# DLRM forward pass: embedding lookup, pairwise interaction and three-layer network

A Trainium2 kernel in raw Bass, and a series of changes to it. Each change is traced through the code, then its result is given.

Of the five engine programs, the tensor, scalar and vector ones walk one list, `order`, over four batch tiles of 128 samples, and the sync and gpsimd ones issue the transfers; explicit semaphores order all five. Embedding rows arrive either by indirect DMA into `rows` and a tensor-engine transpose into `ps_turn`, or, for the tables in `picked` (the last two only in tiles 2 and 3), by one-hot matmuls of a `high` and a `low` half into the first two slots of a `ps_mlp` bank; both paths end in `turned`. `interact` multiplies four samples at a time into `ps_pairs`, and the scalar and vector engines each copy half of the result into `pairs`. Layers 1 to 3 accumulate in the two `ps_mlp` banks, which they share with the picks. Reuse of each PSUM bank is ordered by copy counts such as `picked_act`, `pairs_dve` and `y_ready`, on which the tensor engine waits.

## The inputs

The reference program's inputs, by name, type and shape:

~~~text
r_dense_features: float32 [512, 128]
ids: int32 [512, 26]
tbl_0: float32 [12500, 128]
tbl_1: float32 [1250, 128]
tbl_2: float32 [125000, 128]
tbl_3: float32 [1250, 128]
tbl_4: float32 [12500, 128]
tbl_5: float32 [12500, 128]
tbl_6: float32 [1000, 128]
tbl_7: float32 [1250, 128]
tbl_8: float32 [1250, 128]
tbl_9: float32 [1250, 128]
tbl_10: float32 [12500, 128]
tbl_11: float32 [1250, 128]
tbl_12: float32 [1000, 128]
tbl_13: float32 [1000, 128]
tbl_14: float32 [1250, 128]
tbl_15: float32 [12500, 128]
tbl_16: float32 [1250, 128]
tbl_17: float32 [1000, 128]
tbl_18: float32 [12500, 128]
tbl_19: float32 [1250, 128]
tbl_20: float32 [1000, 128]
tbl_21: float32 [1250, 128]
tbl_22: float32 [1000, 128]
tbl_23: float32 [1250, 128]
tbl_24: float32 [1000, 128]
tbl_25: float32 [12500, 128]
W_top1: float32 [607, 512]
b_top1: float32 [512]
W_top2: float32 [512, 256]
b_top2: float32 [256]
W_top3: float32 [256, 1]
~~~

## The kernel

This version passes the check below.

~~~python
from contextlib import ExitStack
import concourse.bass as bass
from concourse import mybir
P = 128
ALU = mybir.AluOpType
ACT = mybir.ActivationFunctionType
F32 = mybir.dt.float32
F32R = mybir.dt.float32r
I32 = mybir.dt.int32
Q = 4
QP = P // Q
LINE = 4
SAMPLES = 4
SLOT = P
PARTS = 4
CHUNKS = 8
DVE_CHUNKS = (3, 6)
PICKED = (5, 7)
SPREAD = 4
RAW = 2
def dlrm_tower(nc, dense, ids, ids_by_table, tables, W1, b1, W2, b2, W3, out):
    B, D = dense.shape
    F = len(tables)
    N = F + 1
    H1 = W1.shape[1]
    H2 = W2.shape[1]
    TILES = B // P
    M1, M2 = H1 // P, H2 // P
    GROUPS = P // SAMPLES // PARTS
    HB = P // PARTS
    fit = [f for f in range(F) if tables[f].shape[0] <= CHUNKS * P and tables[f].shape[0] % CHUNKS == 0]
    A0, A = PICKED
    picked = fit[-A0:] + fit[-A:-A0]
    K = tables[picked[0]].shape[0] // CHUNKS
    assert all(tables[f].shape[0] == K * CHUNKS for f in picked)
    gathered_tables = [[f for f in range(F) if f not in picked[:n]] for n in PICKED]
    lines = []
    for t in range(TILES):
        features = [0] + [1 + f for f in gathered_tables[t * 2 // TILES]]
        lines += [(t, features[i:i + LINE]) for i in range(0, len(features), LINE)]
    def lines_of(tiles):
        return sum(t < tiles for t, _ in lines)
    COPIES = 2
    AT = COPIES
    COLS = N - 1
    T4 = (COLS - COPIES) // Q
    assert D == P and N + COPIES <= QP and T4 * Q == COLS - COPIES
    assert W1.shape[0] == 2 * D + N * (N - 1) // 2
    def first_pair_row(j):
        return D + j * N - j * (j + 1) // 2
    def runs(features):
        found, i = [], 0
        while i < len(features):
            step = features[i + 1] - features[i] if i + 1 < len(features) else 1
            n = 1
            while i + n < len(features) and features[i + n] == features[i] + n * step:
                n += 1
            if n == 2 and step > 1 and i + 2 < len(features):
                n, step = 1, 1
            found.append((i, features[i], step, n))
            i += n
        return found
    HALF = B // 2
    picks = [(0, a) for a in range(A0)] + [(1, a) for a in range(A)]
    splits = {i: a for i, (h, a) in enumerate(picks) if h == 0 or a >= A0}
    EARLY = A0 + 2
    def first_phase():
        line = 0
        for i in range(EARLY):
            yield "pick", i
            if i in (0, 1, 3, 4):
                yield "turn", line
                line += 1
        while line < lines_of(1):
            yield "turn", line
            line += 1
    def later_phases():
        line, pick = lines_of(1), EARLY
        for t in range(TILES):
            parts = [("interact", PARTS * t + i) for i in range(PARTS)]
            before = [("layer3", t - 1)] if t else []
            after = [("layer3", t)] if t == TILES - 1 else []
            work = [parts[0], *before, "pick", "turn", parts[1], "pick", parts[2], "pick", "turn", parts[3],
                    "turn", ("layer1_low", t), "turn", ("layer1_high", t), "turn", "turn", ("layer2", t), *after]
            for w in work:
                if w == "pick":
                    if pick < len(picks) and (t > 0 or pick not in splits):
                        yield "pick", pick
                        pick += 1
                elif w == "turn":
                    if line < min(lines_of(t + 2), len(lines)):
                        yield "turn", line
                        line += 1
                else:
                    yield w
            assert line == min(lines_of(t + 2), len(lines))
    order = [*first_phase(), *later_phases()]
    def before(what, work):
        return sum(w == what for w, _ in order[:order.index(work)])
    pick_copied_by = ["dve" if i % 2 == 0 else "act" for i in range(len(picks))]
    with ExitStack() as ctx:
        def sb(name, shape, dt=F32):
            return ctx.enter_context(nc.sbuf_tensor(name, shape, dt))
        def psum(name, shape):
            return ctx.enter_context(nc.psum_tensor(name, shape, F32))
        def sem(name):
            return ctx.enter_context(nc.semaphore(name))
        ids_sb = sb("ids_sb", [P, TILES, F], I32)
        ids_spread = sb("ids_spread", [P, SPREAD, HALF], I32)
        dense_sb = sb("dense_sb", [P, TILES, D])
        rows = sb("rows", [P, 2, F - A0, D])
        raw = sb("raw", [K, RAW, CHUNKS, D])
        high = sb("high", [K, A, CHUNKS, D], F32R)
        low = sb("low", [K, A, CHUNKS, D], F32R)
        onehot = sb("onehot", [K, 2, CHUNKS, HALF], F32R)
        row_of = sb("row_of", [K, CHUNKS])
        minus_row_of = sb("minus_row_of", [K, CHUNKS])
        turned = sb("turned", [P, TILES, P, QP])
        pairs = sb("pairs", [P, T4, P])
        ident = sb("ident", [P, P])
        zeros = sb("zeros", [P, H1])
        w_pairs = sb("w_pairs", [P, T4, H1])
        w_dense = sb("w_dense", [P, 2, H1])
        w2 = sb("w2", [P, M1, H2])
        w3 = sb("w3", [P, M2])
        bias1 = sb("bias1", [P, M1])
        bias2 = sb("bias2", [P, M2])
        h1 = sb("h1", [P, M1, P])
        h2 = sb("h2", [P, M2, P])
        y = sb("y", [1, B])
        ps_turn = [psum(f"ps_turn{i}", [P, LINE, P]) for i in range(2)]
        ps_pairs = [psum(f"ps_pairs{i}", [P, GROUPS, SLOT]) for i in range(2)]
        ps_mlp = [psum(f"ps_mlp{i}", [P, LINE, P]) for i in range(2)]
        ps_picked = [ps[:, 0:HALF // P, :] for ps in ps_mlp]
        ids0_loaded = sem("ids0_loaded")
        ids_loaded = sem("ids_loaded")
        dense_loaded = sem("dense_loaded")
        ident_zeroed = sem("ident_zeroed")
        constants_ready = sem("constants_ready")
        zeros_ready = sem("zeros_ready")
        gathered = [sem(f"gathered_{k}") for k in range(len(lines))]
        raw_loaded = [sem(f"raw_loaded_{i}") for i in range(RAW)]
        w_pairs_zeroed = sem("w_pairs_zeroed")
        w_pairs_loaded = sem("w_pairs_loaded")
        w_dense_loaded = sem("w_dense_loaded")
        w_dense_summed = sem("w_dense_summed")
        w2_loaded = sem("w2_loaded")
        small_loaded = sem("small_loaded")
        pads_zeroed = sem("pads_zeroed")
        ids_ready = [sem(f"ids_ready_{i}") for i in range(SPREAD)]
        high_ready = sem("high_ready")
        low_ready = sem("low_ready")
        onehot_dve = sem("onehot_dve")
        distance_act = sem("distance_act")
        onehot_act = sem("onehot_act")
        picked_ps = sem("picked_ps")
        picked_act = sem("picked_act")
        picked_dve = sem("picked_dve")
        turned_ps = sem("turned_ps")
        turned_sb = sem("turned_sb")
        pairs_ps = sem("pairs_ps")
        step0_act = sem("step0_act")
        step0_dve = sem("step0_dve")
        pairs_act = sem("pairs_act")
        pairs_dve = sem("pairs_dve")
        h1_ps = sem("h1_ps")
        h1_act = sem("h1_act")
        h1_dve = sem("h1_dve")
        h2_ps = sem("h2_ps")
        h2_act = sem("h2_act")
        h2_dve = sem("h2_dve")
        y_ps = sem("y_ps")
        y_ready = sem("y_ready")
        y_stored = sem("y_stored")
        def wait_picks(eng, n):
            for who, copied in (("act", picked_act), ("dve", picked_dve)):
                if who in pick_copied_by[:n]:
                    eng.wait_ge(copied, pick_copied_by[:n].count(who))
        def copy_turned(copy, k):
            t, features = lines[k]
            for i, f, step, n in runs(features):
                last = copy(turned[:, t, :, AT + f:AT + f + step * (n - 1) + 1:step],
                            ps_turn[k % 2][:, i:i + n, :].rearrange("d n b -> d b n"))
            for c in range(COPIES):
                f = N - COPIES + c
                if f in features:
                    last = copy(turned[:, t, :, c], ps_turn[k % 2][:, features.index(f), :])
            return last
        def copy_picked(copy, i):
            h, a = picks[i]
            f = 1 + picked[a]
            tiles = slice(h * HALF // P, (h + 1) * HALF // P)
            last = copy(turned[:, tiles, :, AT + f], ps_picked[i % 2])
            if f >= N - COPIES:
                last = copy(turned[:, tiles, :, f - (N - COPIES)], ps_picked[i % 2])
            return last
        def copy_pairs(copy, u, s, q):
            c = s * COLS + q
            b0 = u % PARTS * HB + s
            return copy(pairs[QP * q:QP * q + QP, :, b0:b0 + SAMPLES * (GROUPS - 1) + 1:SAMPLES]
                        .rearrange("i t g -> i g t"),
                        ps_pairs[u % 2][QP * s:QP * s + QP, :, c:c + Q * (T4 - 1) + 1:Q])
        def copy_last_pairs(copy, u, s):
            c = s * COLS + COLS - COPIES
            b0 = u % PARTS * HB + s
            return copy(pairs[0:COPIES, 0:COPIES, b0:b0 + SAMPLES * (GROUPS - 1) + 1:SAMPLES]
                        .rearrange("i t g -> i g t"),
                        ps_pairs[u % 2][QP * s:QP * s + COPIES, :, c:c + COPIES])
        block = ctx.enter_context(nc.Block())
        @block.sync
        def _(sp):
            def spread_ids(i):
                if i >= SPREAD:
                    sp.wait_ge(onehot_dve, 2 * (i - SPREAD + 1))
                    sp.wait_ge(distance_act, i - SPREAD + 1)
                h, a = picks[i]
                f = picked[a]
                sp.dma_start(ids_spread[:, i % SPREAD, :],
                             ids_by_table[f:f + 1, h * HALF:(h + 1) * HALF].to_broadcast([P, HALF]),
                             ).then_inc(ids_ready[i % SPREAD], 16)
            def load_raw(a):
                if a >= RAW:
                    sp.wait_ge(low_ready, a - RAW + 1)
                whole = K // 16 * 16
                table = tables[picked[a]].rearrange("(p c) d -> p c d", c=CHUNKS)
                for p0, p1 in ((0, whole), (whole, K)):
                    sp.dma_start(raw[p0:p1, a % RAW, :, :], table[p0:p1]).then_inc(raw_loaded[a % RAW], 16)
            sp.dma_start(ids_sb[:, 0, :], ids[0:P, :]).then_inc(ids0_loaded, 16)
            load_raw(0)
            spread_ids(0)
            sp.dma_start(ids_sb[:, 1:TILES, :],
                         ids[P:B, :].rearrange("(t p) f -> p t f", p=P)).then_inc(ids_loaded, 16)
            load_raw(1)
            spread_ids(1)
            sp.dma_start(dense_sb[:, :, :], dense.rearrange("(t p) d -> p t d", p=P)).then_inc(dense_loaded, 16)
            spread_ids(2)
            for a in range(RAW, A0):
                load_raw(a)
                spread_ids(a + 1)
            sp.dma_start(w_dense[:, 0, :], W1[0:D, :]).then_inc(w_dense_loaded, 16)
            sp.dma_start(w_dense[:, 1, :], W1[W1.shape[0] - D:W1.shape[0], :]).then_inc(w_dense_loaded, 16)
            sp.dma_start(w2[:, :, :], W2.rearrange("(k p) n -> p k n", p=P)).then_inc(w2_loaded, 16)
            sp.wait_ge(w_pairs_zeroed, 1)
            for j in range(COLS - COPIES):
                q, t4 = j % Q, j // Q
                r = first_pair_row(j)
                sp.dma_start(w_pairs[QP * q + AT + j + 1:QP * q + AT + N, t4, :],
                             W1[r:r + N - 1 - j, :]).then_inc(w_pairs_loaded, 16)
                if j % 4 == 0 and A0 + 1 + j // 4 < len(picks):
                    spread_ids(A0 + 1 + j // 4)
                    if A0 + j // 4 < A:
                        load_raw(A0 + j // 4)
            for c in range(COPIES):
                r = first_pair_row(COLS - COPIES + c)
                sp.dma_start(w_pairs[c:COPIES, c, :], W1[r:r + COPIES - c, :]).then_inc(w_pairs_loaded, 16)
            with nc.allow_non_contiguous_dma(reason="biases and the last weights, one value per partition"):
                sp.dma_start(bias1[:, :], b1.rearrange("(m p) -> p m", p=P)).then_inc(small_loaded, 16)
                sp.dma_start(bias2[:, :], b2.rearrange("(m p) -> p m", p=P)).then_inc(small_loaded, 16)
                sp.dma_start(w3[:, :], W3.rearrange("(m p) o -> p (m o)", p=P)).then_inc(small_loaded, 16)
            sp.wait_ge(y_ready, TILES)
            sp.dma_start(out.rearrange("b o -> o b"), y[:, :]).then_inc(y_stored, 16)
            sp.wait_ge(y_stored, 16)
        @block.gpsimd
        def _(pool):
            nc.gpsimd.memset(ident[:, :], 0.0).then_inc(ident_zeroed, 1)
            pool.wait_ge(ident_zeroed, 1)
            nc.gpsimd.affine_select(out=ident[:, :], in_=ident[:, :], compare_op=ALU.not_equal, fill=1.0,
                                    base=0, pattern=[[-1, P]], channel_multiplier=1).then_inc(constants_ready, 1)
            nc.gpsimd.iota(row_of[:, :], [[1, CHUNKS]], base=0, channel_multiplier=CHUNKS,
                           allow_small_or_imprecise_dtypes=True).then_inc(constants_ready, 1)
            nc.gpsimd.iota(minus_row_of[:, :], [[-1, CHUNKS]], base=0, channel_multiplier=-CHUNKS,
                           allow_small_or_imprecise_dtypes=True).then_inc(constants_ready, 1)
            for t in range(TILES):
                if t == 0:
                    pool.wait_ge(ids0_loaded, 16)
                if t == 1:
                    pool.wait_ge(ids_loaded, 16)
                if t >= 2:
                    pool.wait_ge(turned_ps, lines_of(t - 1))
                for i, f in enumerate(gathered_tables[t * 2 // TILES]):
                    pool.indirect_dma_start(
                        rows[:, t % 2, i, :], None, tables[f],
                        bass.IndirectOffsetOnAxis(ids_sb[:, t, f:f + 1], 0),
                    ).then_inc(gathered[lines_of(t) + (1 + i) // LINE], 16)
        @block.tensor
        def _(pe):
            def pick(i):
                h, a = picks[i]
                pe.wait_ge(high_ready, a + 1)
                pe.wait_ge(low_ready, a + 1)
                if n_layers := before("layer3", ("pick", i)):
                    pe.wait_ge(y_ready, n_layers)
                if i >= 2:
                    wait_picks(pe, i - 1)
                for c in range(CHUNKS):
                    if c == 0:
                        pe.wait_ge(onehot_dve, 2 * i + 1)
                    elif c == DVE_CHUNKS[0]:
                        pe.wait_ge(onehot_dve, 2 * i + 2)
                    elif c == DVE_CHUNKS[1]:
                        pe.wait_ge(onehot_act, i + 1)
                    for part in (high, low):
                        mm = pe.matmul(ps_picked[i % 2].rearrange("d t b -> d (t b)"), part[:, a, c, :],
                                       onehot[:, i % 2, c, :],
                                       start=(c == 0 and part is high), stop=(c == CHUNKS - 1 and part is low))
                mm.then_inc(picked_ps, 1)
            def turn(k):
                t, features = lines[k]
                if k == 0:
                    pe.wait_ge(constants_ready, 1)
                    pe.wait_ge(dense_loaded, 16)
                pe.wait_ge(gathered[k], 16 * (len(features) - (0 in features)))
                if k >= 2:
                    pe.wait_ge(turned_sb, k - 1)
                for i, f in enumerate(features):
                    src = dense_sb[:, t, :] if f == 0 else rows[:, t % 2, LINE * (k - lines_of(t)) + i - 1, :]
                    mm = pe.transpose(ps_turn[k % 2][:, i, :], src, ident[:, :])
                mm.then_inc(turned_ps, 1)
            def interact(u):
                t, part = divmod(u, PARTS)
                if part == 0:
                    if t == 0:
                        pe.wait_ge(pads_zeroed, 2)
                    if t % (TILES // 2) == 0:
                        wait_picks(pe, len(picks) if t else A0)
                    pe.wait_ge(turned_sb, lines_of(t + 1))
                if u >= 2:
                    pe.wait_ge(pairs_act, u - 1)
                    pe.wait_ge(pairs_dve, u - 1)
                for g in range(GROUPS):
                    b0 = part * HB + SAMPLES * g
                    four = turned[:, t, b0:b0 + SAMPLES, :]
                    mm = pe.matmul(ps_pairs[u % 2][:, g, 0:SAMPLES * COLS], four.rearrange("d s n -> d (s n)"),
                                   four[:, :, AT:AT + COLS], start=True, stop=True)
                mm.then_inc(pairs_ps, 1)
            def layer1_out(m):
                return ps_mlp[m // 2][:, m % 2, :]
            def layer1_low(t):
                if t == 0:
                    pe.wait_ge(w_dense_summed, 1)
                else:
                    pe.wait_ge(y_ready, t)
                wait_picks(pe, before("pick", ("layer1_low", t)))
                for m in range(M1):
                    pe.matmul(layer1_out(m), w_dense[:, 0, m * P:m * P + P], turned[:, t, :, AT],
                              start=(m % 2 == 0), stop=False, skip_group_check=True)
                if t == 0:
                    pe.wait_ge(w_pairs_loaded, 16 * COLS)
                pe.wait_ge(pairs_act, PARTS * (t + 1))
                pe.wait_ge(pairs_dve, PARTS * (t + 1))
                layer1_pairs(range(0, M1 // 2))
            def layer1_pairs(ms):
                for m in ms:
                    for t4 in range(T4):
                        mm = pe.matmul(layer1_out(m), w_pairs[:, t4, m * P:m * P + P], pairs[:, t4, :],
                                       start=False, stop=(t4 == T4 - 1), skip_group_check=True)
                mm.then_inc(h1_ps, 1)
            def layer2(t):
                if t == 0:
                    pe.wait_ge(w2_loaded, 16)
                pe.wait_ge(h1_act, t + 1)
                for m in range(M2):
                    for k in range(M1):
                        if m == 0 and k == M1 // 2:
                            pe.wait_ge(h1_dve, t + 1)
                        mm = pe.matmul(ps_mlp[m][:, 2, :], w2[:, k, m * P:m * P + P], h1[:, k, :],
                                       start=(k == 0), stop=(k == M1 - 1))
                    mm.then_inc(h2_ps, 1)
            def layer3(t):
                if t == 0:
                    pe.wait_ge(small_loaded, 48)
                pe.wait_ge(h2_act, t + 1)
                for k in range(M2):
                    if k == 1:
                        pe.wait_ge(h2_dve, t + 1)
                    mm = pe.matmul(ps_mlp[0][0:1, 3, :], w3[:, k:k + 1], h2[:, k, :],
                                   start=(k == 0), stop=(k == M2 - 1))
                mm.then_inc(y_ps, 1)
            for what, n in order:
                if what == "pick":
                    pick(n)
                elif what == "turn":
                    turn(n)
                elif what == "interact":
                    interact(n)
                elif what == "layer1_low":
                    layer1_low(n)
                elif what == "layer1_high":
                    layer1_pairs(range(M1 // 2, M1))
                elif what == "layer2":
                    layer2(n)
                else:
                    layer3(n)
        @block.scalar
        def _(act):
            def copy(dst, src):
                return nc.scalar.activation(dst, src, ACT.Copy)
            def split_high(a):
                act.wait_ge(raw_loaded[a % RAW], 32 * (a // RAW + 1))
                copy(high[:, a, :, :], raw[:, a % RAW, :, :]).then_inc(high_ready, 1)
            def onehot_rest(i):
                act.wait_ge(ids_ready[i % SPREAD], 16 * (i // SPREAD + 1))
                if i >= 2:
                    act.wait_ge(picked_ps, i - 1)
                for c in range(DVE_CHUNKS[1], CHUNKS):
                    last = nc.scalar.activation(onehot[:, i % 2, c, :], ids_spread[0:K, i % SPREAD, :],
                                                ACT.Abs, bias=minus_row_of[:, c:c + 1])
                last.then_inc(distance_act, 1)
                act.wait_ge(distance_act, i + 1)
                part = onehot[:, i % 2, DVE_CHUNKS[1]:CHUNKS, :]
                nc.scalar.activation(part, part.bitcast(F32), ACT.Relu, bias=1.0, scale=-1.0).then_inc(onehot_act, 1)
            act.wait_ge(zeros_ready, 1)
            copy(w_pairs[:, :, :], zeros[:, :].unsqueeze(1).to_broadcast([P, T4, H1])).then_inc(w_pairs_zeroed, 1)
            act.wait_ge(constants_ready, 3)
            split_high(0)
            split_high(1)
            onehot_rest(0)
            for what, n in order:
                if what == "pick":
                    if n + 2 in splits and n + 2 < A0:
                        split_high(splits[n + 2])
                    if n + 1 < len(picks):
                        onehot_rest(n + 1)
                    if pick_copied_by[n] == "act":
                        act.wait_ge(picked_ps, n + 1)
                        copy_picked(copy, n).then_inc(picked_act, 1)
                elif what == "turn":
                    act.wait_ge(turned_ps, n + 1)
                    copy_turned(copy, n).then_inc(turned_sb, 1)
                elif what == "interact":
                    act.wait_ge(pairs_ps, n + 1)
                    for s in range(0, SAMPLES // 2):
                        last = copy_pairs(copy, n, s, 0)
                    last.then_inc(step0_act, 1)
                    for s in range(0, SAMPLES // 2):
                        for q in range(1, Q):
                            copy_pairs(copy, n, s, q)
                    act.wait_ge(step0_act, n + 1)
                    for s in range(0, SAMPLES // 2):
                        last = copy_last_pairs(copy, n, s)
                    last.then_inc(pairs_act, 1)
                elif what == "layer1_low" and n == 0:
                    for a in range(A0, A):
                        split_high(a)
                elif what == "layer1_high":
                    if n == 0:
                        act.wait_ge(small_loaded, 48)
                    act.wait_ge(h1_ps, 2 * n + 1)
                    for m in range(0, M1 // 2):
                        last = nc.scalar.activation(h1[:, m, :], ps_mlp[0][:, m, :], ACT.Relu, bias=bias1[:, m:m + 1])
                    last.then_inc(h1_act, 1)
                elif what == "layer2":
                    act.wait_ge(h2_ps, M2 * n + 1)
                    nc.scalar.activation(h2[:, 0, :], ps_mlp[0][:, 2, :], ACT.Relu,
                                         bias=bias2[:, 0:1]).then_inc(h2_act, 1)
        @block.vector
        def _(dve):
            def copy(dst, src):
                return nc.vector.tensor_copy(dst, src)
            def split_low(a):
                dve.wait_ge(high_ready, a + 1)
                nc.vector.tensor_tensor(low[:, a, :, :], raw[:, a % RAW, :, :], high[:, a, :, :].bitcast(F32),
                                        ALU.subtract).then_inc(low_ready, 1)
            def onehot_first(i):
                dve.wait_ge(ids_ready[i % SPREAD], 16 * (i // SPREAD + 1))
                if i >= 2:
                    dve.wait_ge(picked_ps, i - 1)
                c0 = 0
                for c1 in DVE_CHUNKS:
                    n = [K, c1 - c0, HALF]
                    nc.vector.tensor_tensor(onehot[:, i % 2, c0:c1, :],
                                            ids_spread[0:K, i % SPREAD, :].unsqueeze(1).to_broadcast(n),
                                            row_of[:, c0:c1].unsqueeze(2).to_broadcast(n),
                                            ALU.is_equal).then_inc(onehot_dve, 1)
                    c0 = c1
            nc.vector.memset(zeros[:, :], 0.0).then_inc(zeros_ready, 1)
            for h in range(2):
                nc.vector.memset(turned[:, h * TILES // 2:(h + 1) * TILES // 2, :, AT + N:QP],
                                 0.0).then_inc(pads_zeroed, 1)
            dve.wait_ge(constants_ready, 3)
            split_low(0)
            onehot_first(0)
            for what, n in order:
                if what == "pick":
                    if n + 1 in splits and n + 1 < A0:
                        split_low(splits[n + 1])
                    if n + 1 < len(picks):
                        onehot_first(n + 1)
                    if pick_copied_by[n] == "dve":
                        dve.wait_ge(picked_ps, n + 1)
                        copy_picked(copy, n).then_inc(picked_dve, 1)
                    if n == EARLY - 1:
                        dve.wait_ge(w_dense_loaded, 32)
                        nc.vector.tensor_tensor(w_dense[:, 0, :], w_dense[:, 0, :], w_dense[:, 1, :],
                                                ALU.add).then_inc(w_dense_summed, 1)
                elif what == "interact":
                    dve.wait_ge(pairs_ps, n + 1)
                    for s in range(SAMPLES // 2, SAMPLES):
                        last = copy_pairs(copy, n, s, 0)
                    last.then_inc(step0_dve, 1)
                    for s in range(SAMPLES // 2, SAMPLES):
                        for q in range(1, Q):
                            copy_pairs(copy, n, s, q)
                    dve.wait_ge(step0_dve, n + 1)
                    for s in range(SAMPLES // 2, SAMPLES):
                        last = copy_last_pairs(copy, n, s)
                    last.then_inc(pairs_dve, 1)
                elif what == "layer1_low" and n == 0:
                    for a in range(A0, A):
                        split_low(a)
                elif what == "layer1_high":
                    if n == 0:
                        dve.wait_ge(small_loaded, 48)
                    dve.wait_ge(h1_ps, 2 * n + 2)
                    for m in range(M1 // 2, M1):
                        last = nc.vector.tensor_scalar(h1[:, m, :], ps_mlp[1][:, m % 2, :], bias1[:, m:m + 1], 0.0,
                                                       ALU.add, ALU.max)
                    last.then_inc(h1_dve, 1)
                elif what == "layer2":
                    dve.wait_ge(h2_ps, M2 * n + 2)
                    nc.vector.tensor_scalar(h2[:, 1, :], ps_mlp[1][:, 2, :], bias2[:, 1:2], 0.0,
                                            ALU.add, ALU.max).then_inc(h2_dve, 1)
                elif what == "layer3":
                    dve.wait_ge(y_ps, n + 1)
                    copy(y[:, n * P:n * P + P], ps_mlp[0][0:1, 3, :]).then_inc(y_ready, 1)
_TABLES = 26
_INS = (["r_dense_features", "ids"] + [f"tbl_{i}" for i in range(_TABLES)]
        + ["W_top1", "b_top1", "W_top2", "b_top2", "W_top3"])
def kernel(**inputs):
    import numpy as _np
    import concourse.bacc as _bacc
    from concourse import mybir as _mybir
    from concourse.bass_utils import run_bass_kernel_spmd as _run
    nc = _bacc.Bacc("TRN2", target_bir_lowering=False, num_devices=1)
    arrays, args = {}, {}
    for name in _INS:
        a = _np.ascontiguousarray(inputs[name])
        arrays[f"in_{name}_dram"] = a
        args[name] = nc.dram_tensor(f"in_{name}_dram", a.shape, _mybir.dt.from_np(a.dtype), kind="ExternalInput").ap()
    a = _np.ascontiguousarray(_np.asarray(inputs["ids"]).T)
    arrays["in_ids_by_table_dram"] = a
    args["ids_by_table"] = nc.dram_tensor("in_ids_by_table_dram", a.shape, _mybir.dt.from_np(a.dtype),
                                          kind="ExternalInput").ap()
    out = nc.dram_tensor("out_dram", (inputs["ids"].shape[0], 1), _mybir.dt.float32, kind="ExternalOutput").ap()
    dlrm_tower(nc, args["r_dense_features"], args["ids"], args["ids_by_table"], [args[f"tbl_{i}"] for i in range(_TABLES)],
               args["W_top1"], args["b_top1"], args["W_top2"], args["b_top2"], args["W_top3"], out)
    r = _run(nc, [arrays], core_ids=[0])
    return r.results[0]["out_dram"]
~~~

## The check

Each version is built for the chip and then run in the instruction-level simulator with its race detector on. The run must end, and the outputs must be finite and agree with the reference within bounds. A version can fail by a data race (a PSUM bank conflict among them), a semaphore race, a deadlock, NaN or inf, wrong values, a read of memory that it has not written, or a refusal by the build. The simulator fills memory that was never written with NaN and refuses most reads of bytes that still belong to an earlier tile.

## Change 1, to the kernel above

~~~diff
--- before.py
+++ after.py
@@ -80,8 +80,10 @@
             parts = [("interact", PARTS * t + i) for i in range(PARTS)]
             before = [("layer3", t - 1)] if t else []
             after = [("layer3", t)] if t == TILES - 1 else []
-            work = [parts[0], *before, "pick", "turn", parts[1], "pick", parts[2], "pick", "turn", parts[3],
-                    "turn", ("layer1_low", t), "turn", ("layer1_high", t), "turn", "turn", ("layer2", t), *after]
+            picks_now = ["pick", None, "pick", "pick"] if t == 0 else [None, "pick", "pick", None]
+            work = [parts[0], *before, picks_now[0], parts[1], picks_now[1], "turn", parts[2], picks_now[2], "turn",
+                    parts[3], picks_now[3], "turn", ("layer1_low", t), "turn", ("layer1_high", t), "turn", "turn",
+                    ("layer2", t), *after]
             for w in work:
                 if w == "pick":
                     if pick < len(picks) and (t > 0 or pick not in splits):
@@ -91,7 +93,7 @@
                     if line < min(lines_of(t + 2), len(lines)):
                         yield "turn", line
                         line += 1
-                else:
+                elif w:
                     yield w
             assert line == min(lines_of(t + 2), len(lines))
     order = [*first_phase(), *later_phases()]
~~~

The change moves the picks and turns to other places among the `interact` items of each tile, with a separate pick layout for tile 0, and skips `None` entries. Two things are to be checked: whether `order` still holds every pick before the first `interact` of tile `TILES // 2`, and whether the `y_ready` and picked-copy waits still order each reuse of `ps_mlp` after its last read.

`first_phase` yields picks 0 to 6. Tile 0's list holds `"pick"` three times, and 7, 8 and 9 are not in `splits`, so all three are yielded. Tile 1's two yield 10 and 11, the last of twelve. Each list holds six `"turn"` entries, enough for lines 6 to 11 and 12 to 16, and `elif w` drops each `None`. The first `interact` of tile 2 follows all twelve picks, and its `wait_picks` asks for six copies from each engine, which the six even and six odd picks supply.

Pick i writes `ps_mlp[i % 2]` after `wait_picks(pe, i - 1)`, which covers pick i - 2, the bank's previous pick. `layer1_low` of tile 0 waits for ten copies, five per engine. Picks 10 and 11 stand behind layer 3 of tile 0, so `n_layers` is 1. The `y_ready` they wait for follows `y_ps`, `h2_act` and `h2_dve`, and before those `h1_act` and `h1_dve`: every slot has been read. `layer1_low` of tile 1 waits for twelve copies and `y_ready` 1; tiles 2 and 3 wait for `y_ready` 2 and 3.

Verdict: it passes the check.

Result: the version passed the check.

## Change 2, to the kernel above

~~~diff
--- before.py
+++ after.py
@@ -91,7 +91,7 @@
                     if line < min(lines_of(t + 2), len(lines)):
                         yield "turn", line
                         line += 1
-                else:
+                elif w:
                     yield w
             assert line == min(lines_of(t + 2), len(lines))
     order = [*first_phase(), *later_phases()]
@@ -131,6 +131,7 @@
         ps_turn = [psum(f"ps_turn{i}", [P, LINE, P]) for i in range(2)]
         ps_pairs = [psum(f"ps_pairs{i}", [P, GROUPS, SLOT]) for i in range(2)]
         ps_mlp = [psum(f"ps_mlp{i}", [P, LINE, P]) for i in range(2)]
+        ps_h1 = [ps_mlp[0][:, 0, :], ps_mlp[0][:, 1, :], ps_mlp[1][:, 0, :], ps_pairs[0][:, 0, :]]
         ps_picked = [ps[:, 0:HALF // P, :] for ps in ps_mlp]
         ids0_loaded = sem("ids0_loaded")
         ids_loaded = sem("ids_loaded")
@@ -333,8 +334,6 @@
                     mm = pe.matmul(ps_pairs[u % 2][:, g, 0:SAMPLES * COLS], four.rearrange("d s n -> d (s n)"),
                                    four[:, :, AT:AT + COLS], start=True, stop=True)
                 mm.then_inc(pairs_ps, 1)
-            def layer1_out(m):
-                return ps_mlp[m // 2][:, m % 2, :]
             def layer1_low(t):
                 if t == 0:
                     pe.wait_ge(w_dense_summed, 1)
@@ -342,27 +341,33 @@
                     pe.wait_ge(y_ready, t)
                 wait_picks(pe, before("pick", ("layer1_low", t)))
                 for m in range(M1):
-                    pe.matmul(layer1_out(m), w_dense[:, 0, m * P:m * P + P], turned[:, t, :, AT],
-                              start=(m % 2 == 0), stop=False, skip_group_check=True)
+                    if m == M1 - 1:
+                        pe.wait_ge(pairs_act, PARTS * t + PARTS - 1)
+                        pe.wait_ge(pairs_dve, PARTS * t + PARTS - 1)
+                    pe.matmul(ps_h1[m], w_dense[:, 0, m * P:m * P + P], turned[:, t, :, AT],
+                              start=(m != 1), stop=False, skip_group_check=True)
                 if t == 0:
                     pe.wait_ge(w_pairs_loaded, 16 * COLS)
                 pe.wait_ge(pairs_act, PARTS * (t + 1))
                 pe.wait_ge(pairs_dve, PARTS * (t + 1))
-                layer1_pairs(range(0, M1 // 2))
-            def layer1_pairs(ms):
-                for m in ms:
-                    for t4 in range(T4):
-                        mm = pe.matmul(layer1_out(m), w_pairs[:, t4, m * P:m * P + P], pairs[:, t4, :],
-                                       start=False, stop=(t4 == T4 - 1), skip_group_check=True)
-                mm.then_inc(h1_ps, 1)
+                for m in range(0, M1 // 2):
+                    layer1_pairs(m)
+            def layer1_pairs(m):
+                for t4 in range(T4):
+                    mm = pe.matmul(ps_h1[m], w_pairs[:, t4, m * P:m * P + P], pairs[:, t4, :],
+                                   start=False, stop=(t4 == T4 - 1), skip_group_check=True)
+                if m > 0:
+                    mm.then_inc(h1_ps, 1)
             def layer2(t):
                 if t == 0:
                     pe.wait_ge(w2_loaded, 16)
-                pe.wait_ge(h1_act, t + 1)
+                pe.wait_ge(h1_act, 2 * t + 1)
                 for m in range(M2):
                     for k in range(M1):
-                        if m == 0 and k == M1 // 2:
+                        if m == 0 and k == M1 - 2:
                             pe.wait_ge(h1_dve, t + 1)
+                        if m == 0 and k == M1 - 1:
+                            pe.wait_ge(h1_act, 2 * t + 2)
                         mm = pe.matmul(ps_mlp[m][:, 2, :], w2[:, k, m * P:m * P + P], h1[:, k, :],
                                        start=(k == 0), stop=(k == M1 - 1))
                     mm.then_inc(h2_ps, 1)
@@ -386,7 +391,8 @@
                 elif what == "layer1_low":
                     layer1_low(n)
                 elif what == "layer1_high":
-                    layer1_pairs(range(M1 // 2, M1))
+                    for m in range(M1 // 2, M1):
+                        layer1_pairs(m)
                 elif what == "layer2":
                     layer2(n)
                 else:
@@ -445,10 +451,11 @@
                 elif what == "layer1_high":
                     if n == 0:
                         act.wait_ge(small_loaded, 48)
-                    act.wait_ge(h1_ps, 2 * n + 1)
-                    for m in range(0, M1 // 2):
-                        last = nc.scalar.activation(h1[:, m, :], ps_mlp[0][:, m, :], ACT.Relu, bias=bias1[:, m:m + 1])
-                    last.then_inc(h1_act, 1)
+                    for ms, made in (((0, 1), 1), ((3,), 3)):
+                        act.wait_ge(h1_ps, 3 * n + made)
+                        for m in ms:
+                            last = nc.scalar.activation(h1[:, m, :], ps_h1[m], ACT.Relu, bias=bias1[:, m:m + 1])
+                        last.then_inc(h1_act, 1)
                 elif what == "layer2":
                     act.wait_ge(h2_ps, M2 * n + 1)
                     nc.scalar.activation(h2[:, 0, :], ps_mlp[0][:, 2, :], ACT.Relu,
@@ -511,11 +518,9 @@
                 elif what == "layer1_high":
                     if n == 0:
                         dve.wait_ge(small_loaded, 48)
-                    dve.wait_ge(h1_ps, 2 * n + 2)
-                    for m in range(M1 // 2, M1):
-                        last = nc.vector.tensor_scalar(h1[:, m, :], ps_mlp[1][:, m % 2, :], bias1[:, m:m + 1], 0.0,
-                                                       ALU.add, ALU.max)
-                    last.then_inc(h1_dve, 1)
+                    dve.wait_ge(h1_ps, 3 * n + 2)
+                    nc.vector.tensor_scalar(h1[:, 2, :], ps_h1[2], bias1[:, 2:3], 0.0,
+                                            ALU.add, ALU.max).then_inc(h1_dve, 1)
                 elif what == "layer2":
                     dve.wait_ge(h2_ps, M2 * n + 2)
                     nc.vector.tensor_scalar(h2[:, 1, :], ps_mlp[1][:, 2, :], bias2[:, 1:2], 0.0,
~~~

The change moves the fourth layer-1 output block into `ps_pairs[0][:, 0, :]`, signals `h1_ps` three times per tile, and redivides the ReLU work between the scalar and vector engines. Two things are to be checked: whether `ps_pairs[0]` is read out before each change of owner between `interact` and layer 1, and whether the new `h1_ps`, `h1_act` and `h1_dve` counts match their increments.

`interact` writes `ps_pairs[0]` for u = 4t and 4t + 2. Before block 3's first matmul, `layer1_low` waits for 4t + 3 on `pairs_act` and `pairs_dve`, which rise once per u, so the copies through u = 4t + 2 are done; u = 4t + 3 uses `ps_pairs[1]`. `start=(m != 1)` gives block 3 a start of its own, which by the Trainium skill's PSUM page clears that bank's written bits; block 1 overwrites on the bits cleared by block 0. The next writer, `interact` 4t + 4, stands behind `layer2(t)`, whose last wait is `h1_act` at 2t + 2, raised after the scalar engine has read `ps_h1[3]`.

`layer1_pairs` raises `h1_ps` for m = 1, 2, 3, three per tile. The scalar engine reads blocks 0 and 1 at 3n + 1, where block 0 is covered because matmuls complete in program order, and block 3 at 3n + 3. The vector engine reads block 2 at 3n + 2. `h1_act` rises twice per tile and `h1_dve` once. `layer2` takes k = 0, 1 at `h1_act` 2t + 1, k = 2 at `h1_dve` t + 1 and k = 3 at `h1_act` 2t + 2.

Verdict: it passes the check.

Result: the version passed the check.

## Change 3, on top of change 2

~~~diff
--- before.py
+++ after.py
@@ -80,8 +80,10 @@
             parts = [("interact", PARTS * t + i) for i in range(PARTS)]
             before = [("layer3", t - 1)] if t else []
             after = [("layer3", t)] if t == TILES - 1 else []
-            work = [parts[0], *before, "pick", "turn", parts[1], "pick", parts[2], "pick", "turn", parts[3],
-                    "turn", ("layer1_low", t), "turn", ("layer1_high", t), "turn", "turn", ("layer2", t), *after]
+            picks_now = ["pick", None, "pick", "pick"] if t == 0 else [None, "pick", "pick", None]
+            work = [parts[0], *before, picks_now[0], parts[1], picks_now[1], "turn", parts[2], picks_now[2], "turn",
+                    parts[3], picks_now[3], "turn", ("layer1_low", t), "turn", ("layer1_high", t), "turn", "turn",
+                    ("layer2", t), *after]
             for w in work:
                 if w == "pick":
                     if pick < len(picks) and (t > 0 or pick not in splits):
~~~

The change rearranges the picks and turns among each tile's `interact` items, using one pick layout for tile 0 and another for later tiles. Two things are to be checked: whether every pick is yielded after its `split_high` and `split_low` and before the first `interact` of tile `TILES // 2`, and whether each `pick` writes `ps_mlp` only after the earlier contents have been read.

`split_high` runs for tables 0 and 1 before the loop and for 2, 3, 4 at picks 0, 1, 2; `split_low` runs for table 0 before the loop and for 1 to 4 at picks 0 to 3. Picks 5 to 9 reuse tables 0 to 4. Tables 5 and 6 are split at `("layer1_low", 0)`, and only picks 10 and 11 read them. `first_phase` yields picks 0 to 6, tile 0's three entries yield 7, 8, 9, and tile 1's two yield 10 and 11. So each pick follows its splits, and all twelve precede tile 2.

`wait_picks(pe, i - 1)` makes pick i wait for the copy of pick i - 2, the previous pick in `ps_mlp[i % 2]`. The layers of tile 0 begin after `wait_picks(pe, 10)`. Picks 10 and 11 come after `("layer3", 0)` and wait for `y_ready` 1. That copy of slot 3 follows `h2_act` and `h2_dve` for slot 2, and `layer2(0)` had waited for `h1_act` 2 and `h1_dve` 1, which cover the layer-1 slots. `layer1_low` of tile 1 then waits for twelve copies, so each owner finds its bank read out.

Verdict: it passes the check.

Result: the version passed the check.

## Change 4, to the kernel above

~~~diff
--- before.py
+++ after.py
@@ -63,12 +63,15 @@
     HALF = B // 2
     picks = [(0, a) for a in range(A0)] + [(1, a) for a in range(A)]
     splits = {i: a for i, (h, a) in enumerate(picks) if h == 0 or a >= A0}
-    EARLY = A0 + 2
+    TURN_AT = (0, 1, 3, 4)
+    EARLY = 7
     def first_phase():
         line = 0
         for i in range(EARLY):
             yield "pick", i
-            if i in (0, 1, 3, 4):
+            if i == 0:
+                yield "turn_dense", 0
+            if i in TURN_AT:
                 yield "turn", line
                 line += 1
         while line < lines_of(1):
@@ -80,7 +83,8 @@
             parts = [("interact", PARTS * t + i) for i in range(PARTS)]
             before = [("layer3", t - 1)] if t else []
             after = [("layer3", t)] if t == TILES - 1 else []
-            work = [parts[0], *before, "pick", "turn", parts[1], "pick", parts[2], "pick", "turn", parts[3],
+            first = ["pick"] if t == 0 else []
+            work = [parts[0], *before, *first, parts[1], "pick", "turn", parts[2], "pick", "turn", parts[3],
                     "turn", ("layer1_low", t), "turn", ("layer1_high", t), "turn", "turn", ("layer2", t), *after]
             for w in work:
                 if w == "pick":
@@ -97,7 +101,8 @@
     order = [*first_phase(), *later_phases()]
     def before(what, work):
         return sum(w == what for w, _ in order[:order.index(work)])
-    pick_copied_by = ["dve" if i % 2 == 0 else "act" for i in range(len(picks))]
+    LAST_LINE = lines_of(1) - 1
+    pick_copied_by = ["act" if i % 2 else "dve" for i in range(len(picks))]
     with ExitStack() as ctx:
         def sb(name, shape, dt=F32):
             return ctx.enter_context(nc.sbuf_tensor(name, shape, dt))
~~~

The change adds a `("turn_dense", 0)` item after the first pick, rearranges picks and turns in `later_phases`, and introduces `TURN_AT`, `LAST_LINE` and a literal `EARLY`. Two things are to be checked: whether each engine's loop over `order` sends `turn_dense` to a branch whose waits can be met there, and whether all picks still precede the first `interact` of tile `TILES // 2`.

The tensor engine's loop tests for `"pick"`, `"turn"`, `"interact"`, `"layer1_low"`, `"layer1_high"` and `"layer2"`; its final `else` calls `layer3(n)`. `("turn_dense", 0)` therefore runs `layer3(0)` directly after pick 0, and that begins with `pe.wait_ge(small_loaded, 48)`. The scalar and vector loops have no branch for the name and go on.

The sync engine issues the `small_loaded` transfers after `spread_ids(6)`, which waits for `distance_act` at 6 - 4 + 1 = 3. The scalar engine has raised it twice, in `onehot_rest(0)` and, at pick 0, `onehot_rest(1)`. The third comes at pick 1, behind turn 0's `act.wait_ge(turned_ps, n + 1)`. `turned_ps` is 0, because `turn(0)` stands behind `layer3(0)` on the tensor engine. Tensor waits for sync, sync for scalar, scalar for tensor.

The next wait in `layer3`, `h2_act` at 1, is equally unreachable, since `layer2(0)` lies later in the same program, but the wait on `small_loaded` comes first. The picks themselves are well placed, 7 to 9 in tile 0 and 10, 11 in tile 1, yet the tensor engine never gets beyond the `layer3(0)` that follows pick 0.

Verdict: it deadlocks.

Result: the version deadlocked.

~~~text
DeadlockException: Deadlock detected!
simulate(): machine quiescent with 8 timeline(s) still parked — deadlock:
  Core 0: ACT waits for PE, PE waits for SP, SP waits for ACT.
  Core 0: ACT is stuck at I-1177 (Activation, kernel.py:402): turned_ps (Sem149) is 0 and must be >= 1. PE I-425 (Matmult, kernel.py:322) would add 1, but comes 7 instructions after I-415, where PE is stuck; 21 more instructions would add to it.
  Core 0: PE is stuck at I-415 (EventSemaphore, just before kernel.py:381): small_loaded (Sem135) is 0 and must be >= 48. SP I-132 (DMACopy, kernel.py:262) would add 16, but comes 40 instructions after I-85, where SP is stuck; 2 more instructions would add to it.
[cut]
~~~
